# A change to a kernel

A Trainium2 kernel in raw Bass. Each change is traced through the code before it is run; then its result is given, and at the end why.

## The inputs

The reference program's inputs, by name, type and shape:

~~~text
L0_attn_a_x: float32 [16, 512, 128]
L0_attn_a_w_in: float32 [384, 128]
L0_attn_a_b_in: float32 [384]
L0_attn_a_w_out: float32 [128, 128]
L0_attn_a_b_out: float32 [128]
L0_attn_b_Wqkv: float32 [384, 128]
L0_attn_b_Wo: float32 [128, 128]
L0_attn_b_log_xi: float32 [16]
L0_attn_b_pi_gate_logit: float32 [16]
L0_attn_b_e_gate_logit: float32 [16]
L0_ffn_gate_w: float32 [16, 128]
L0_ffn_Wg: float32 [16, 256, 128]
L0_ffn_Wu: float32 [16, 256, 128]
L0_ffn_Wd: float32 [16, 128, 256]
L0_ffn_Ws_g: float32 [256, 128]
L0_ffn_Ws_u: float32 [256, 128]
L0_ffn_Ws_d: float32 [128, 256]
~~~

## The kernel

This version passes the check below. Parts that the changes do not touch are left out, as marked.

~~~python
from contextlib import ExitStack
import math
import numpy as np
import concourse.bass as bass
from concourse import mybir
F32 = mybir.dt.float32
BF16 = mybir.dt.bfloat16
U32 = mybir.dt.uint32
I32 = mybir.dt.int32
ALU = mybir.AluOpType
ACT = mybir.ActivationFunctionType
AX = mybir.AxisListType
P = 128
B, N, D = 16, 512, 128
H, DH = 16, 8
T = N // P
# ... lines 17 to 19 left out
MASKED = -1.0e30
STRIDE_A, SEG_A = 4, 64
SLOT = 64
# ... lines 23 to 29 stand in the diff
        return
    eng.wait_ge(sem, value)
def need_apart(eng, sem, value, least):
    if isinstance(value, int):
        return need(eng, sem, value)
    at = eng.to_reg(value)
    eng.wait_ge(sem, least)
    eng.wait_ge(sem, at)
class Count:
    def __init__(self, sem, per_turn):
        self.sem, self.per_turn = sem, per_turn
    def turn(self, i):
        self.base, self.n = self.per_turn * i, 0
    def add(self, ins):
        ins.then_inc(self.sem, 1)
        self.n += 1
    def wait(self, eng):
        eng.wait_ge(self.sem, self.base + self.n)
    def wait_apart(self, eng):
        need_apart(eng, self.sem, self.base + self.n, self.n)
    def end(self, what):
        assert self.n == self.per_turn, (what, self.n, self.per_turn)
def live(m, count):
    return not isinstance(m, int) or 0 <= m < count
def pipeline(eng, body, count, peel, drain):
    for n in range(peel):
        body(n, n % 2, n // 2)
    with eng.Fori(peel // 2, count // 2) as j:
        body(2 * j, 0, j)
        body(2 * j + 1, 1, j)
    for n in range(count, count + drain):
        body(n, n % 2, n // 2)
def moe_block(nc, tag, src, dst, xn_dram, gate_w, w_exp, w_sh, wd_sh):
# ... lines 63 to 66 left out
    with ExitStack() as ctx:
        def sb(name, shape, dt=F32):
            return ctx.enter_context(nc.sbuf_tensor(f"{tag}_{name}", shape, dt))
        def sem(name):
            return ctx.enter_context(nc.semaphore(f"{tag}_{name}"))
        ps = ctx.enter_context(nc.psum_tensor(f"{tag}_ps", [P, 8, 512], F32))
        ident = sb("ident", [P, P])
# ... lines 74 to 83 left out
        xnT = sb("xnT", [P, 2, N])
# ... lines 85 to 105 left out
        pool_setup = sem("pool_setup")
        vchain = sem("vchain")
# ... lines 108 to 176 left out
        def _(pool):
            nc.gpsimd.memset(ident[:], 0.0).then_inc(pool_setup, 1)
            nc.gpsimd.memset(expo[:], -0.5).then_inc(pool_setup, 1)
            nc.gpsimd.iota(roff_i[:], [[0, 1]], base=0, channel_multiplier=1).then_inc(pool_setup, 1)
            pool.wait_ge(pool_setup, 3)
            nc.gpsimd.affine_select(out=ident[:], in_=ident[:], compare_op=ALU.not_equal, fill=1.0, base=0,
                                    pattern=[[-1, P]], channel_multiplier=1).then_inc(pool_setup, 1)
# ... lines 184 to 210 left out
        def _(act):
            def shared_step(n, s, half):
# ... lines 213 to 216 left out
                nc.scalar.activation(xnT[:, s, :], ps[:, 0, :], ACT.Copy).then_inc(xnT_ready, 1)
                for j in range(FJ):
                    act.wait_ge(gu_done, FJ * n + j + 1)
                    need(act, h_ready, FJ * (n - 1) + j + 1)
                    nc.scalar.activation(gel[:, j, :], ps[:, 2 + 2 * j, :], ACT.Gelu).then_inc(gelu_done, 1)
# ... lines 222 to 224 left out
            def expert_step(n, s, half):
# ... lines 226 to 229 left out
                nc.scalar.activation(xgT[:, s, :].rearrange("p (a c) -> p a c", a=2), ps[:, 0:2, :], ACT.Copy)\
                    .then_inc(xgT_ready, 1)
                for u in range(UNITS):
# ... lines 233 to 235 left out
                    elif n == 0:
                        act.wait_ge(h_ready, FJ * B)
                    nc.scalar.activation(gel[:, u % 2, :], ps[:, 2 + 2 * (u % 2), :], ACT.Gelu).then_inc(e_gelu, 1)
            pipeline(act, expert_step, E, 2, 0)
        @block.tensor
        def _(pe):
            pe.wait_ge(pool_setup, 4)
            pe.wait_ge(consts_loaded, 48)
            def shared_step(n, s, half):
# ... lines 245 to 251 left out
                if live(m, B):
                    pe.wait_ge(h_ready, FJ * (m + 1))
                    need(pe, y_ready, m - 1)
                    for t in range(T):
                        for j in range(FJ):
                            last = nc.tensor.matmul(ps[:, 6 + ms, t * D:(t + 1) * D],
# ... lines 258 to 260 left out
                if live(n, B):
                    pe.wait_ge(xnT_ready, n + 1)
                    need(pe, logits_read, n)
                    for t in range(T):
                        last = nc.tensor.matmul(ps[:, 1, t * E:(t + 1) * E], xnT[:, s, t * P:(t + 1) * P], gw[:],
                                                start=True, stop=True)
                    last.then_inc(logits_done, 1)
                    for j in range(FJ):
                        need(pe, h_ready, FJ * (n - 1) + j + 1)
                        for half_w in range(2):
                            last = nc.tensor.matmul(ps[:, 2 + 2 * j + half_w, :],
                                                    wsh[:, half_w * FE + j * P:half_w * FE + (j + 1) * P],
                                                    xnT[:, s, :], start=True, stop=True)
# ... lines 274 to 276 left out
            for g in range(2):
                for t in range(T):
                    last = nc.tensor.transpose(ps[:, g, t * P:(t + 1) * P], pr[:, g, t, :], ident[:])
            last.then_inc(rows_turned, 1)
            pe.wait_ge(top_ready, 1)
            for g in range(2):
                nc.tensor.transpose(ps[:, 2, g * P:(g + 1) * P],
                                    topd[:, g, :, :].rearrange("p a c -> p (a c)"), ident[:])
                last = nc.tensor.transpose(ps[:, 3, g * P:(g + 1) * P],
                                           posd[:, g, :, :].rearrange("p a c -> p (a c)"), ident[:])
            last.then_inc(top_turned, 1)
            def expert_step(n, s, half):
                if live(n, E):
# ... lines 290 to 293 left out
                    for k in range(PAIRS):
                        last = nc.tensor.transpose(ps[:, k // 4, (k % 4) * P:(k % 4 + 1) * P], xg[:, s, k, :],
                                                   ident[:])
                    last.then_inc(e_turned, 1)
                m, ms = n - 1, 1 - s
                if live(m, E):
                    pe.wait_ge(e_h, UNITS * (m + 1))
                    need(pe, eo_ready, m)
                    for k in range(PAIRS):
                        for j in range(FJ):
                            last = nc.tensor.matmul(ps[:, 6 + k // 4, (k % 4) * D:(k % 4 + 1) * D],
# ... lines 305 to 308 left out
                if live(n, E):
                    pe.wait_ge(xgT_ready, n + 1)
                    pe.wait_ge(w_loaded[s], 16 * (half + 1))
                    for u in range(UNITS):
# ... lines 313 to 315 left out
                        for half_w in range(2):
                            last = nc.tensor.matmul(ps[:, 2 + 2 * (u % 2) + half_w, :],
# ... lines 318 to 322 left out
        def _(dve):
            chain = Count(vchain, 2 * T)
            def shared_step(n, s, half):
                if live(n, B):
                    chain.turn(n)
                    dve.wait_ge(x_loaded, 16 * (n + 1))
                    for t in range(T):
                        chain.add(nc.vector.bn_stats(stats[:, s, t, :], xr[:, bass.ds(n * T + t, 1), :]
                                                     .rearrange("p a d -> p (a d)")))
                    chain.wait_apart(dve)
                    for t in range(T):
                        chain.add(nc.vector.bn_aggr(mv[:, s, t, :], stats[:, s, t, :]))
                    chain.wait(dve)
# ... lines 336 to 345 left out
                    chain.end("normalisation")
                m, ms = n - 1, 1 - s
                if live(m, B):
                    dve.wait_ge(logits_done, m + 1)
                    nc.vector.tensor_copy(lg[:, bass.ds(m * T, T), :],
                                          ps[:, 1, 0:T * E].rearrange("p (t e) -> p t e", e=E))\
                        .then_inc(logits_read, 1)
                    need(dve, down_done, m - 1)
                    for j in range(FJ):
                        dve.wait_ge(gelu_done, FJ * m + j + 1)
                        nc.vector.tensor_tensor(hT[:, ms, j, 0:512], gel[:, j, :], ps[:, 3 + 2 * j, :], ALU.mult)\
                            .then_inc(h_ready, 1)
                m, ms = n - 2, s
                if live(m, B):
# ... lines 360 to 362 left out
                    nc.vector.tensor_tensor(y[:, ms, :, :], ps[:, 6 + ms, :].rearrange("p (t d) -> p t d", d=D),
                                            xr[:, bass.ds(m * T, T), :], ALU.add).then_inc(y_ready, 1)
            pipeline(dve, shared_step, B, 4, 2)
            at = [2 * T * B]
            def link(ins):
                ins.then_inc(vchain, 1)
                at[0] += 1
                dve.wait_ge(vchain, at[0])
# ... lines 371 to 385 left out
            dve.wait_ge(pool_setup, 4)
# ... lines 387 to 391 left out
            link(nc.vector.tensor_copy(rows[:], ps[:, 0:2, :]))
            for r in range(CAP // 8):
                at8 = slice(8 * r, 8 * r + 8)
                for g in range(2):
                    last = nc.vector.max(top[:, g, at8], rows[:, g, :])
                    last.then_inc(vchain, 1)
                    at[0] += 1
                for g in range(2):
                    dve.wait_ge(vchain, at[0] - 1 + g)
                    nc.vector.max_index(pos[:, g, at8], top[:, g, at8], rows[:, g, :]).then_inc(vchain, 1)
                at[0] += 2
                if r < CAP // 8 - 1:
                    for g in range(2):
                        dve.wait_ge(vchain, at[0] - 1 + g)
                        nc.vector.match_replace(rows[:, g, :], top[:, g, at8], rows[:, g, :], -1.0)\
                            .then_inc(vchain, 1)
                    at[0] += 2
                dve.wait_ge(vchain, at[0])
# ... lines 410 to 416 left out
            for g in range(2):
                for a in range(2):
                    rows_a = slice(a * CAP, (a + 1) * CAP)
                    for bank, out in ((2, weight), (3, tok_v)):
                        v = ps[rows_a, bank, g * P:(g + 1) * P].rearrange("p (k a e) -> p a e k", a=2, e=E)
# ... lines 422 to 424 left out
            def expert_step(n, s, half):
                m, ms = n - 1, 1 - s
                if live(m, E):
# ... lines 428 to 430 left out
                    for c in range(2):
                        last = nc.vector.tensor_tensor(
                            eo[:, ms, 4 * c:4 * c + 4, :], ps[:, 6 + c, :].rearrange("p (k d) -> p k d", d=D),
# ... lines 434 to 436 left out
                if live(n, E):
                    need(dve, e_down, n - 1)
                    for u in range(UNITS):
                        a, j = u // FJ, u % FJ
                        dve.wait_ge(e_gelu, UNITS * n + u + 1)
                        nc.vector.tensor_tensor(hT[:, s, j, a * 512:(a + 1) * 512], gel[:, u % 2, :],
                                                ps[:, 3 + 2 * (u % 2), :], ALU.mult).then_inc(e_h, 1)
            pipeline(dve, expert_step, E, 4, 2)
class Step:
    def __init__(self, i, odd, now, before, filled0, read0, first_slot, least=None):
        self.i, self.odd, self.now, self.before = i, odd, now, before
        self.filled0, self.read0, self.first_slot = filled0, read0, first_slot
        self.least = least or self
        self.uses = [u for u in now if u[1]]
        self.uses_before = [u for u in before if u[1]]
        self.at = {label: k for k, (label, _) in enumerate(self.uses)}
    def slot(self, label):
        return (self.first_slot + self.at[label]) % 3
    def filled(self, label):
        return self.filled0 + self.at[label] + 1
    def read(self, label):
        k = self.at[label]
        reader = self.uses[k][1]
        return reader, self.read0[reader] + sum(r == reader for _, r in self.uses[:k + 1])
    def read_before(self, label):
        k = [u[0] for u in self.uses_before].index(label)
        reader = self.uses_before[k][1]
        return reader, self.read0[reader] - sum(r == reader for _, r in self.uses_before[k + 1:])
    def freed(self, label):
        k = self.at[label] - 3
        if k >= 0:
            return self.read(self.uses[k][0])
        if len(self.uses_before) + k >= 0:
            return self.read_before(self.uses_before[k][0])
        return None
def attention_block(nc, tag, src, dst, turns, w_qkv, w_o, causal_tiles, bias=None, gates=None, keep=None):
# ... lines 473 to 478 stand in the diff
    for half in range(2):
        for t in range(T):
            n_keys = P * len(seen(t))
            pitch = {128: 128, 256: 256}.get(n_keys, 512)
# ... lines 483 to 485 left out
    for s in range(SETS):
        heads = range(4 * s, 4 * s + 4)
        if whole:
# ... lines 489 to 493 left out
    where = {(h, k): (g, col) for g, parts in enumerate(exp_groups) for h, k, col in parts}
    NG, NM = len(exp_groups), len(max_groups)
    GS = NG // SETS
    RING = 2 * GS
    max_half, exp_half = NM // 2, NG // 2
    split_at, turn_at = (9, 14) if whole else (4, 7)
    LEAD = 3
    def events(i):
        x, m, e, f = (0 <= i + d < turns for d in (2, 1, 0, -1))
        out = []
        def add(stage, *named):
            if stage:
# ... lines 506 to 534 stand in the diff
        return out
    loop_pairs = max(0, (turns - 4) // 2)
    def counts(i):
        uses = [r for _, r in events(i) if r]
        return {"filled": len(uses), **{r: uses.count(r) for r in ("act", "dve")}}
    def step_of(i):
        before = [counts(j) for j in range(-2, i)]
        total = {key: sum(c[key] for c in before) for key in ("filled", "act", "dve")}
        return Step(i, i % 2, events(i), events(i - 1), total["filled"], total, total["filled"] % 3)
    def step_in_loop(n, odd):
        least, full = step_of(2 + odd), counts(2)
        ahead = {key: least.read0[key] + 2 * full[key] * (n - 1) for key in full}
        assert 2 * full["filled"] % 3 == 0
        return Step(2 * n + odd, odd, least.now, least.before, ahead["filled"], ahead, least.first_slot, least)
    def run(eng, work):
# ... lines 550 to 552 left out
        if loop_pairs:
            with eng.Fori(1, 1 + loop_pairs) as n:
# ... lines 555 to 558 left out
    with ExitStack() as ctx:
        def sb(name, shape, dt=F32):
            return ctx.enter_context(nc.sbuf_tensor(f"{tag}_{name}", shape, dt))
        def sem(name):
            return ctx.enter_context(nc.semaphore(f"{tag}_{name}"))
# ... lines 564 to 570 stand in the diff
        wo = sb("wo", [P, D])
        xr = sb("xr", [P, turns * T, D])
        stats = sb("stats", [P, T, 6])
# ... lines 574 to 578 left out
        xnT = sb("xnT", [P, T * P])
        qkv = sb("qkv", [P, 2, T, 3 * D])
        rest = sb("rest", [P, 2, T, D])
        stk = sb("stk", [P, 2, 2, T * H, SLOT], BF16)
# ... lines 583 to 592 stand in the diff
        y = sb("y", [P, T, D])
        consts_loaded = sem("consts_loaded")
        pool_setup = sem("pool_setup")
# ... lines 596 to 599 left out
        vchain = sem("vchain")
# ... lines 601 to 605 left out
        psum_filled = sem("psum_filled")
        psum_read = {"act": sem("psum_read_by_scalar"), "dve": sem("psum_read_by_vector")}
        v_copied = sem("v_copied")
# ... lines 609 to 615 stand in the diff
        y_free = sem("y_free")
        kept = sem("kept")
        y_stored = sem("y_stored")
        if whole:
            lin = sb("lin", [P, 3, H])
            gts = sb("gts", [P, 3, H])
            pos_i = sb("pos_i", [P, T], I32)
            posf = sb("posf", [P, T])
            freq = sb("freq", [P, DH // 2])
            th0 = sb("th0", [P, T, DH // 2])
            th = sb("th", [P, T, H, DH // 2])
            turnsf = sb("turnsf", [P, T * H * DH // 2])
            ang = sb("ang", [P, T * H * DH // 2])
            cs = sb("cs", [P, 2, T, 2, H * DH // 2])
            rot = sb("rot", [P, T, 2 * D])
            tmp = sb("tmp", [P, 4, T, D])
            dec = sb("dec", [P, T * H])
            decr = sb("decr", [P, 2, T * H])
        else:
            brow = sb("brow", [1, 4 * D])
            ones1 = sb("ones1", [1, P])
# ... lines 637 to 651 stand in the diff
                sp.dma_start(xr[:, bass.ds(j * T, T), :], src(j)).then_inc(x_loaded, 16)
            load(0)
            sp.dma_start(wqkv[:], w_qkv).then_inc(consts_loaded, 16)
            sp.dma_start(wo[:], w_o).then_inc(consts_loaded, 16)
            if whole:
                for c in range(3):
                    sp.dma_start(lin[:, c, :], gates[c].unsqueeze(0).to_broadcast([P, H]))\
# ... lines 659 to 664 left out
            def work(step):
                i = step.i
                for label, _ in step.now:
# ... lines 668 to 671 left out
                    elif label == "proj":
                        wait_read(sp, step, "proj")
# ... lines 674 to 679 left out
        @block.gpsimd
        def _(pool):
            nc.gpsimd.memset(expo[:], -0.5).then_inc(pool_setup, 1)
# ... lines 683 to 690 stand in the diff
            nc.gpsimd.affine_select(out=mask_q[:], in_=mask_q[:], compare_op=ALU.is_ge, fill=MASKED, base=0,
# ... lines 692 to 705 stand in the diff
                    value = float(np.float32(math.pi) ** np.float32(1.0 - 2 * f / DH))
# ... lines 707 to 715 stand in the diff
                i, j, odd = step.i, step.i + 2, step.odd
                labels = [label for label, _ in step.now]
                if "aggregate" in labels:
# ... lines 719 to 729 stand in the diff
                        pool.wait_ge(setup_done, 1)
                    chain.turn(j)
                    wait_read(pool, step, "qkv1")
                    even, one = (qkv[:, odd, :, bass.ds(o, D, step=2)] for o in range(2))
                    cos, sin = (cs[:, c, :, :, :].rearrange("p t a x -> p t (a x)") for c in range(2))
                    for c, (a, b) in enumerate(((even, cos), (one, sin), (even, sin), (one, cos))):
                        chain.add(nc.gpsimd.tensor_tensor(tmp[:, c, :, :], a, b, ALU.mult))
                    chain.wait(pool)
                    need(pool, split_done, j)
                    nc.gpsimd.tensor_tensor(rot[:, :, bass.ds(0, D, step=2)], tmp[:, 0, :, :], tmp[:, 1, :, :],
                                            ALU.subtract)
# ... lines 741 to 753 stand in the diff
            if whole:
                act.wait_ge(consts_loaded, 80)
                nc.scalar.activation(gts[:, :, :], lin[:, :, :], ACT.Exp, scale=-1.0).then_inc(setup_act, 1)
                for c in range(2):
                    act.wait_ge(setup_chain, ANGLE_STEPS[c])
                    nc.scalar.activation(cs[:, c, :, 0, :], ang[:].rearrange("p (t x) -> p t x", t=T), ACT.Sin)
                    nc.scalar.activation(cs[:, c, :, 1, :], ang[:].rearrange("p (t x) -> p t x", t=T), ACT.Sin)\
                        .then_inc(setup_act, 1)
# ... lines 762 to 772 stand in the diff
                    act.wait_ge(psum_filled, step.filled(label))
                    if label[:3] == "exp":
                        g = int(label[3:])
                        if g % GS == 0:
                            need(act, pv_done, SETS * i + g // GS - 1)
                        nc.scalar.activation(pT[:, g % RING, :], here, ACT.Exp, scale=SCALE)\
                            .then_inc(psum_read["act"], 1)
                    elif label[:3] == "qkv":
                        c = int(label[3:])
                        if c == 0:
                            need(act, v_copied, i + 1)
                            need(act, split_done, i + 1)
                        nc.scalar.activation(qkv[:, odd, 2 * c:2 * c + 2, :],
                                             here.rearrange("p (a x) -> p a x", a=2)[:, :, 0:3 * D],
                                             ACT.Copy).then_inc(psum_read["act"], 1)
                    elif label == "oT":
                        nc.scalar.activation(oT[:], here[:, 0:T * P], ACT.Copy).then_inc(psum_read["act"], 1)
                    else:
                        out, turn = {"k0": (kT, odd), "k1": (kT, 1 - odd), "r0": (qT, odd), "r1": (qT, odd)}[label]
                        c = int(label[1])
                        nc.scalar.activation(out[:, turn, 4 * c:4 * c + 4, :],
                                             here.bitcast(BF16).rearrange("p (a x) -> p a x", a=4),
                                             ACT.Copy).then_inc(psum_read["act"], 1)
            run(act, work)
        @block.tensor
        def _(pe):
            pe.wait_ge(pool_setup, POOL_SETUP[whole])
            pe.wait_ge(consts_loaded, 80 if whole else 48)
# ... lines 801 to 839 stand in the diff
                            for t in range(T):
                                at = ((pair % 4) * T + t) * P
                                last = nc.tensor.transpose(
                                    out.bitcast(BF16)[:, at:at + P],
# ... lines 844 to 855 stand in the diff
                            nc.tensor.matmul(out[:, col:col + n_keys], side(qT, 1 - odd, h, ROWS1, t * P, P),
                                             side(kT, 1 - odd, h, ROWS1, seen(t)[0] * P, n_keys),
                                             start=True, stop=False)
                            diag = col + n_keys - P
# ... lines 860 to 869 stand in the diff
                                             side(qT, odd, h, ROWS2, k * P, n_q), start=True, stop=False)
                            last = nc.tensor.matmul(out[:, col:col + P], identb[:], mask_k[:], start=False, stop=True)
                    elif kind == "xnT":
                        need_apart(pe, xn_ready, i + 3, least + 3)
# ... lines 874 to 881 stand in the diff
                            last = nc.tensor.matmul(part, xnT[:, t * P:(t + 1) * P], wqkv[:], start=True, stop=whole)
# ... lines 883 to 901 stand in the diff
                            if not whole:
                                last = nc.tensor.matmul(part, ones1[:], brow[0:1, 3 * D:4 * D],
# ... lines 904 to 907 left out
        def _(dve):
            if whole:
                at = [0]
                def link(ins):
                    ins.then_inc(setup_chain, 1)
                    at[0] += 1
                    dve.wait_ge(setup_chain, at[0])
# ... lines 915 to 917 left out
                dve.wait_ge(pool_setup, POOL_SETUP[whole])
                link(nc.vector.tensor_copy(posf[:], pos_i[:]))
                link(nc.vector.tensor_tensor(gts[:, 0, :], gts[:, 0, :], gts[:, 2, :], ALU.mult))
                dec_v = dec[:].rearrange("p (t h) -> p t h", h=H)
                link(nc.vector.tensor_tensor(dec_v, posf[:].unsqueeze(2).to_broadcast([P, T, H]),
                                             gts[:, 0:1, :].to_broadcast([P, T, H]), ALU.mult))
                link(nc.vector.tensor_scalar(dec[:], dec[:], 1.0 / SCALE, None, ALU.mult))
                k_dec = [[stk[:, turn, 1, :, DECAY_AT + c] for c in range(3)] for turn in range(2)]
# ... lines 926 to 931 left out
                link(nc.vector.tensor_tensor(th0[:, :, :], posf[:].unsqueeze(2).to_broadcast([P, T, DH // 2]),
                                             freq[:].unsqueeze(1).to_broadcast([P, T, DH // 2]), ALU.mult))
                for t in range(T):
                    link(nc.vector.tensor_tensor(th[:, t, :, :], th0[:, t:t + 1, :].to_broadcast([P, H, DH // 2]),
                                                 gts[:, 1, :].unsqueeze(2).to_broadcast([P, H, DH // 2]), ALU.mult))
# ... lines 937 to 939 left out
                for c, quarter in enumerate((0.25, 0.0)):
# ... lines 941 to 949 left out
                    assert at[0] == ANGLE_STEPS[c], at
                dve.wait_ge(setup_act, 3)
# ... lines 952 to 958 stand in the diff
                source = rot if whole else qkv[:, step.odd, :, :]
                def part(c, n):
                    return stk[:, step.odd, c, :, n * DH:(n + 1) * DH].rearrange("p (t h) e -> p t h e", h=H)
                def whole_value(c):
                    return source[:, :, c * D:(c + 1) * D].rearrange("p t (h e) -> p t h e", e=DH)
                def left(c):
                    return rest[:, c, :, :].rearrange("p t (h e) -> p t h e", e=DH)
                if c_step == 0:
                    if whole:
                        dve.wait_ge(rotated, step.i + 3)
                    else:
                        wait_read(dve, step, "qkv1")
                    if "r1" in step.at:
                        dve.wait_ge(psum_filled, step.filled("r1"))
                    for c in range(2):
                        chain.add(nc.vector.tensor_copy(part(c, 0), whole_value(c)))
                elif c_step == 1:
                    chain.wait(dve)
                    for c in range(2):
                        chain.add(nc.vector.tensor_tensor(left(c), whole_value(c), part(c, 0), ALU.subtract))
                elif c_step == 2:
                    chain.wait(dve)
                    for c in range(2):
                        chain.add(nc.vector.tensor_copy(part(c, 4), left(c)))
                else:
                    chain.wait(dve)
# ... lines 985 to 991 stand in the diff
                    return xr[:, bass.ds(j * T + t, 1), :].rearrange("p a d -> p (a d)")
                for label, reader in step.now:
                    if label == "stats":
                        chain.turn(j)
                        dve.wait_ge(x_loaded, 16 * (j + 1))
# ... lines 997 to 1003 stand in the diff
                        nc.vector.tensor_scalar(ve[:], mv[:, :, 1], EPS, None, ALU.add).then_inc(var_ready, 1)
                    elif label == "xn":
                        dve.wait_ge(rstd_ready, j + 1)
                        for t in range(T):
                            last = nc.vector.tensor_scalar(xn[:, t, :], tile(t), mv[:, t, 0:1], rstd[:, t:t + 1],
                                                           ALU.subtract, ALU.mult)
# ... lines 1010 to 1015 stand in the diff
                        wait_read(dve, step, f"max{NM - 1}")
                        neg_chain.add(nc.vector.tensor_scalar(mrest[:, 0, :], mx[:], -1.0, None, ALU.mult))
# ... lines 1018 to 1026 left out
                        neg_chain.end("maximum")
                    if reader != "dve":
# ... lines 1029 to 1031 left out
                    if label[:3] == "max":
                        t, h0, heads, n_keys, pitch = max_groups[int(label[3:])]
                        nc.vector.tensor_reduce(
                            mx[:, t * H + h0:t * H + h0 + heads].rearrange("p (x a) -> p a x", a=2),
                            here.rearrange("p (a x k) -> p a x k", a=2, k=pitch)[:, :, :, 0:n_keys],
                            AX.X, ALU.max).then_inc(psum_read["dve"], 1)
                    elif label == "xnT":
                        nc.vector.tensor_copy(xnT[:], here[:, 0:T * P]).then_inc(psum_read["dve"], 1)
                    elif label in ("q0", "q1"):
                        c, turn = (0, odd) if label == "q0" else (1, 1 - odd)
                        nc.vector.tensor_copy(qT[:, turn, 4 * c:4 * c + 4, :],
                                              here.bitcast(BF16).rearrange("p (a x) -> p a x", a=4))\
                            .then_inc(psum_read["dve"], 1)
                    elif label == "sums":
                        sums = here.rearrange("p (a x) -> p a x", a=2)[:, :, 0:T // 2 * H * (DH + 1)]\
                            .rearrange("p a (x e) -> p a x e", e=DH + 1)
                        sum_chain.turn(i - 1)
                        sum_chain.add(nc.vector.reciprocal(osum[:, :, :], sums[:, :, :, DH]))
                        sum_chain.wait(dve)
                        nc.vector.tensor_tensor(on[:, :, :].rearrange("p (a t) (h e) -> p a (t h) e", a=2, e=DH),
                                                sums[:, :, :, 0:DH],
                                                osum[:, :, :].unsqueeze(3).to_broadcast([P, 2, T // 2 * H, DH]),
                                                ALU.mult).then_inc(psum_read["dve"], 1)
                    elif label == "proj":
                        dve.wait_ge(y_free, i)
                        nc.vector.tensor_tensor(y[:, :, :], here[:, 0:T * D].rearrange("p (t d) -> p t d", d=D),
                                                xr[:, bass.ds((i - 1) * T, T), :], ALU.add)\
                            .then_inc(psum_read["dve"], 1)
# ... lines 1060 to 1099 left out
~~~

## The check

Each version is built for the chip and then run in the instruction-level simulator with its race detector on. The run must end, and the outputs must be finite and agree with the reference within bounds. A version can fail by a data race, a semaphore race, a deadlock, NaN or inf, wrong values, a read of memory that it has not written, or a refusal by the build. The simulator fills memory that was never written with NaN and refuses most reads of bytes that still belong to an earlier tile. The race detector takes semaphore waits and drains, with what follows from them, as order. Queue order serves between TensorE's matmuls and transposes, except in the row-tile case below; on another engine it does not order a compute instruction's write after an earlier compute instruction's read, whatever the distance. It also counts as data races, when nothing orders them, two engines on one PSUM bank and 32-partition quadrant, reads included; two matmuls from different row tiles of one tiling mode into one bank and quadrant; and two Pool instructions in which different Q7 cores both read or both write the same 16 partitions, the cores being counted from each operand's start partition. A wait on an engine's compute instruction covers its earlier compute instructions. Most reads of SBUF or PSUM bytes last written under another tensor's name are refused, padding included.

## Change 1, to the kernel above

~~~diff
--- before.py
+++ after.py
@@ -23,7 +23,7 @@
 DECAY_AT, MAX_AT = 6 * DH, 6 * DH + 3
 ROWS1, ROWS2 = MAX_AT, MAX_AT + 3
 ANGLE_STEPS = (25, 32)
-POOL_SETUP = {True: 21, False: 19}
+POOL_SETUP = {True: 26, False: 24}
 SCALE = 1.0 / math.sqrt(DH)
 def need(eng, sem, value):
     if isinstance(value, int) and value <= 0:
@@ -473,6 +473,8 @@
     whole = causal_tiles
     SETS = H // 4
     WIDE = P // 4
+    BANKS = ((0, 1, 2), (3,))
+    bank_of = {s: b for b, sets in enumerate(BANKS) for s in sets}
     seen = (lambda t: range(t + 1)) if whole else (lambda t: range(t, t + 1))
     askers = (lambda k: range(k, T)) if whole else (lambda k: range(k, k + 1))
     max_groups = []
@@ -506,29 +508,36 @@
                 out.extend(named)
         def max_group(g):
             add(m and g < NM, (f"max{g}", "dve"))
-        add(m, ("k1", "act"), ("q1", "dve"))
         max_group(0)
         add(x, ("stats", None))
+        add(f, ("pv30", None), ("ot0", None))
         max_group(1)
         add(x, ("aggregate", None))
-        add(e, ("r0", "act"), ("r1", "act"))
-        add(f, ("pv3", None))
+        add(f, ("pv31", None))
+        add(e, ("r0", "act"))
+        add(f, ("pv32", None))
         max_group(2)
         add(x, ("xn", None))
+        add(f, ("pv33", None))
         for g in range(NG):
             add(e, (f"exp{g}", "act"))
             max_group(g + LEAD)
-            add(f and g == 0, ("ot3", None))
+            add(f and g == 0, ("ot1", None))
+            add(m and g == (1 if whole else 0), ("k1", "act"))
+            add(m and g == (2 if whole else 0), ("q1", "dve"))
+            add(e and g == (4 if whole else 1), ("r1", "act"))
             add(f and g == 1, ("sums", "dve"))
             add(x and g == 1, ("xnT", "dve"))
             add(f and g == 3, ("oT", "act"))
-            add(x and g == 2, ("qkv0", "act"), ("qkv1", "act"))
+            add(x and g == 2, ("qkv0", "act"))
+            add(x and g == 3, ("qkv1", "act"))
             add(f and g == 4, ("proj", "dve"))
             for s in range(SETS - 1):
-                add(e and g == GS * (s + 1) + 1, (f"pv{s}", None))
-                add(e and g == min(GS * (s + 1) + 3, NG - 1), (f"ot{s}", None))
+                for k in range(T):
+                    add(e and g == GS * (s + 1) + 1 + (k if whole else 0), (f"pv{s}{k}", None))
             for c in range(4):
                 add(x and g == min(split_at + c, NG - 1), (f"split{c}", None))
+            add(x and g == min(split_at + 4, NG - 1), ("stack", None))
             add(x and g == turn_at, ("k0", "act"))
             add(x and g == min(turn_at + 1, NG - 1), ("q0", "dve"))
         add(m, ("negative_max", None))
@@ -564,7 +573,7 @@
         ps = ctx.enter_context(nc.psum_tensor(f"{tag}_ps", [P, 8, 512], F32))
         ident = sb("ident", [P, P])
         identb = sb("identb", [P, P], BF16)
-        select = sb("select", [P, 4, DH + 1])
+        select = sb("select", [P, 3, 4, DH + 1])
         mask_q = sb("mask_q", [P, P], BF16)
         mask_k = sb("mask_k", [P, P], BF16)
         wqkv = sb("wqkv", [P, 3 * D])
@@ -583,10 +592,11 @@
         qT = sb("qT", [P, 2, H // 2, T * P], BF16)
         kT = sb("kT", [P, 2, H // 2, T * P], BF16)
         v1 = sb("v1", [P, T, H, WIDE])
+        v1_sets = [(4 * s, (DH + 1) * (s % 3)) for s in range(SETS)]
         mx = sb("mx", [P, T * H])
         mrest = sb("mrest", [P, 2, T * H])
         pT = sb("pT", [P, RING, 1024])
-        ot = sb("ot", [P, SETS, T * P])
+        ot = sb("ot", [P, 2, T * P])
         osum = sb("osum", [P, 2, T * H // 2])
         on = sb("on", [P, T, D])
         oT = sb("oT", [P, T * P])
@@ -609,7 +619,7 @@
         pool_chain = sem("pool_chain")
         rotated = sem("rotated")
         split_done = sem("split_done")
-        stack_ready = sem("stack_ready")
+        stack_ready = {"act": sem("q_stack_ready"), "dve": sem("k_stack_ready")}
         neg_max_ready = sem("neg_max_ready")
         pv_done = sem("pv_done")
         ot_copied = sem("ot_copied")
@@ -637,15 +647,9 @@
         block = ctx.enter_context(nc.Block())
         def slot(k):
             return ps[:, 2 * k:2 * k + 2, :].rearrange("p a c -> p (a c)")
-        def wait_for(eng, found, least, apart):
-            if found is None:
-                return
-            if apart:
-                need_apart(eng, psum_read[found[0]], found[1], least[1])
-            else:
-                eng.wait_ge(psum_read[found[0]], found[1])
-        def wait_read(eng, step, label, apart=False):
-            wait_for(eng, step.read(label), step.least.read(label), apart)
+        def wait_read(eng, step, label):
+            reader, count = step.read(label)
+            eng.wait_ge(psum_read[reader], count)
         @block.sync
         def _(sp):
             def load(j):
@@ -683,8 +687,9 @@
             nc.gpsimd.memset(ident[:], 0.0).then_inc(pool_setup, 1)
             nc.gpsimd.memset(mask_q[:], 0.0).then_inc(pool_setup, 1)
             nc.gpsimd.memset(mask_k[:], 0.0).then_inc(pool_setup, 1)
+            nc.gpsimd.memset(stk[:, :, :, :, DECAY_AT:SLOT].rearrange("p a b n s -> p (a b n) s"), 0.0)\
+                .then_inc(pool_setup, 1)
             nc.gpsimd.memset(v1[:], 0.0).then_inc(pool_setup, 1)
-            nc.gpsimd.memset(stk[:], 0.0).then_inc(pool_setup, 1)
             pool.wait_ge(pool_setup, 6)
             nc.gpsimd.affine_select(out=ident[:], in_=ident[:], compare_op=ALU.not_equal, fill=1.0, base=0,
                                     pattern=[[-1, P]], channel_multiplier=1).then_inc(pool_setup, 1)
@@ -692,14 +697,18 @@
                                     pattern=[[-1, P]], channel_multiplier=1).then_inc(pool_setup, 1)
             nc.gpsimd.affine_select(out=mask_k[:], in_=mask_k[:], compare_op=ALU.is_ge, fill=MASKED, base=0,
                                     pattern=[[1, P]], channel_multiplier=-1).then_inc(pool_setup, 1)
-            nc.gpsimd.memset(v1[:, :, :, DH:DH + 1], 1.0).then_inc(pool_setup, 1)
+            for h, c in v1_sets:
+                nc.gpsimd.memset(v1[:, :, h:h + 4, c + DH:c + DH + 1], 1.0).then_inc(pool_setup, 1)
             for turn in range(2):
                 nc.gpsimd.memset(stk[:, turn, 0, :, DECAY_AT:DECAY_AT + 3], 1.0).then_inc(pool_setup, 1)
                 nc.gpsimd.memset(stk[:, turn, 1, :, MAX_AT:MAX_AT + 3], 1.0).then_inc(pool_setup, 1)
-            pool.wait_ge(pool_setup, 14)
+            pool.wait_ge(pool_setup, 17)
             nc.gpsimd.tensor_copy(identb[:], ident[:]).then_inc(pool_setup, 1)
-            nc.gpsimd.tensor_copy(select[:], ident[:].rearrange("p (j c) -> p j c", c=WIDE)[:, :, 0:DH + 1])\
-                .then_inc(pool_setup, 1)
+            for n in range(3):
+                c = (DH + 1) * n
+                nc.gpsimd.tensor_copy(select[:, n, :, :],
+                                      ident[:].rearrange("p (j c) -> p j c", c=WIDE)[:, :, c:c + DH + 1])\
+                    .then_inc(pool_setup, 1)
             if whole:
                 nc.gpsimd.iota(pos_i[:], [[P, T]], base=0, channel_multiplier=1).then_inc(pool_setup, 1)
                 for f in range(DH // 2):
@@ -707,9 +716,9 @@
                     nc.gpsimd.memset(freq[:, f:f + 1], value).then_inc(pool_setup, 1)
             else:
                 nc.gpsimd.memset(ones1[:], 1.0).then_inc(pool_setup, 1)
-                pool.wait_ge(pool_setup, 17)
+                pool.wait_ge(pool_setup, 22)
                 nc.gpsimd.memset(mask_q[SEG_A:P, 0:SEG_A], MASKED).then_inc(pool_setup, 1)
-                pool.wait_ge(pool_setup, 18)
+                pool.wait_ge(pool_setup, 23)
                 nc.gpsimd.memset(mask_k[0:SEG_A, SEG_A:P], MASKED).then_inc(pool_setup, 1)
             chain = Count(pool_chain, 4)
             def work(step):
@@ -719,11 +728,12 @@
                     pool.wait_ge(var_ready, j + 1)
                     nc.gpsimd.tensor_tensor(rstd[:], ve[:], expo[:], ALU.pow).then_inc(rstd_ready, 1)
                 if "exp0" in labels:
-                    if "pv3" in labels:
+                    if "pv33" in labels:
                         need_apart(pool, pv_done, SETS * i, SETS * step.least.i)
-                    for t in range(T):
-                        last = nc.gpsimd.tensor_copy(v1[:, t, :, 0:DH],
-                                                     qkv[:, odd, t, 2 * D:3 * D].rearrange("p (h e) -> p h e", e=DH))
+                    for h, c in v1_sets:
+                        last = nc.gpsimd.tensor_copy(v1[:, :, h:h + 4, c:c + DH],
+                                                     qkv[:, odd, :, 2 * D + h * DH:2 * D + (h + 4) * DH]
+                                                     .rearrange("p t (h e) -> p t h e", e=DH))
                     last.then_inc(v_copied, 1)
                 if "qkv1" in labels and whole:
                     if isinstance(i, int) and i == -2:
@@ -741,13 +751,6 @@
                     nc.gpsimd.tensor_tensor(rot[:, :, bass.ds(1, D, step=2)], tmp[:, 2, :, :], tmp[:, 3, :, :],
                                             ALU.add).then_inc(rotated, 1)
                     chain.end("rotation")
-                if "split3" in labels:
-                    need_apart(pool, split_done, j + 1, step.least.i + 3)
-                    for c, copies in ((1, ((0, 3), (0, 5), (4, 1))), (0, ((0, 1), (0, 2), (4, 3)))):
-                        for a, b in copies:
-                            last = nc.gpsimd.tensor_copy(stk[:, odd, c, :, b * DH:(b + 1) * DH],
-                                                         stk[:, odd, c, :, a * DH:(a + 1) * DH])
-                    last.then_inc(stack_ready, 1)
             run(pool, work)
         @block.scalar
         def _(act):
@@ -762,11 +765,16 @@
             def work(step):
                 i, odd = step.i, step.odd
                 for label, reader in step.now:
+                    if label == "stack":
+                        act.wait_ge(split_done, i + 3)
+                        for a, b in ((0, 1), (0, 2), (4, 3)):
+                            last = nc.scalar.activation(stk[:, odd, 0, :, b * DH:(b + 1) * DH],
+                                                        stk[:, odd, 0, :, a * DH:(a + 1) * DH], ACT.Copy)
+                        last.then_inc(stack_ready["act"], 1)
                     if label[:2] == "ot":
-                        s = int(label[2:])
-                        done = SETS * i + s + 1 if s < SETS - 1 else SETS * i
-                        act.wait_ge(pv_done, done)
-                        nc.scalar.activation(ot[:, s, :], ps[:, 6 + s % 2, :], ACT.Copy).then_inc(ot_copied, 1)
+                        b = int(label[2:])
+                        act.wait_ge(pv_done, SETS * (i - 1) + BANKS[b][-1] + 1)
+                        nc.scalar.activation(ot[:, b, :], ps[:, 6 + b, :], ACT.Copy).then_inc(ot_copied, 1)
                     if reader != "act":
                         continue
                     here = slot(step.slot(label))
@@ -801,39 +809,54 @@
             def side(x, turn, h, rows, c0, n):
                 r0 = SLOT * (h % 2)
                 return x[r0:r0 + rows, turn, h // 2, c0:c0 + n]
+            def wait_reads(step, *uses):
+                for reader in psum_read:
+                    found = [(use(step.least)[1], use) for use in uses
+                             if use(step.least) is not None and use(step.least)[0] == reader]
+                    if found:
+                        count, use = max(found, key=lambda x: x[0])
+                        need_apart(pe, psum_read[reader], use(step)[1], count)
             def work(step):
                 i, odd, least = step.i, step.odd, step.least.i
                 for label, reader in step.now:
                     if label[:2] == "pv":
-                        s = int(label[2:])
-                        if s < SETS - 1:
-                            done, ahead = SETS * i + s, SETS * least + s
-                            wait_read(pe, step, f"exp{GS * (s + 1) - 1}", True)
+                        s, k = int(label[2]), int(label[3])
+                        if k > 0:
+                            pass
+                        elif s < SETS - 1:
+                            wait_reads(step, lambda x: x.read(f"exp{GS * (s + 1) - 1}"))
                         else:
-                            done, ahead = SETS * i - 1, SETS * least - 1
-                            wait_for(pe, step.read_before(f"exp{NG - 1}"),
-                                     step.least.read_before(f"exp{NG - 1}"), True)
-                        if s == 0:
+                            wait_reads(step, lambda x: x.read_before(f"exp{NG - 1}"))
+                        if s == 0 and k == 0:
                             need_apart(pe, v_copied, i + 1, least + 1)
-                        need_apart(pe, ot_copied, done - 1, ahead - 1)
-                        for k in range(T):
-                            for h in range(4 * s, 4 * s + 4):
-                                g, col = where[h, k]
-                                n_q, row = len(askers(k)) * P, WIDE * (h % 4)
-                                last = nc.tensor.matmul(ps[row:row + WIDE, 6 + s % 2, k * P:k * P + n_q],
-                                                        v1[:, k, h, :], pT[:, g % RING, col:col + n_q],
-                                                        start=(k == 0 or not whole), stop=(k == T - 1 or not whole),
-                                                        tile_position=(0, row))
-                        last.then_inc(pv_done, 1)
+                            need_apart(pe, ot_copied, 2 * i, 2 * least)
+                        b = bank_of[s]
+                        for h in range(4 * s, 4 * s + 4):
+                            g, col = where[h, k]
+                            n_q, row = len(askers(k)) * P, WIDE * (h % 4)
+                            last = nc.tensor.matmul(ps[row:row + WIDE, 6 + b, k * P:k * P + n_q],
+                                                    v1[:, k, h, :], pT[:, g % RING, col:col + n_q],
+                                                    start=(s == BANKS[b][0] and k == 0),
+                                                    stop=(s == BANKS[b][-1] and k == T - 1),
+                                                    tile_position=(0, row))
+                        if k == T - 1:
+                            last.then_inc(pv_done, 1)
                     if not reader:
                         continue
                     out = slot(step.slot(label))
-                    wait_for(pe, step.freed(label), step.least.freed(label), True)
+                    needed = {"max0": [lambda x: x.read_before("k0"), lambda x: x.read_before("q0")],
+                              f"max{max_half}": [lambda x: x.read("k1"), lambda x: x.read("q1")],
+                              "exp0": [lambda x: x.read("r0")], f"exp{exp_half}": [lambda x: x.read("r1")],
+                              "qkv0": [lambda x: x.read("xnT")], "oT": [lambda x: x.read("sums")],
+                              "proj": [lambda x: x.read("oT")]}.get(label, [])
+                    wait_reads(step, lambda x: x.freed(label), *needed)
                     kind, number = label.rstrip("0123456789"), int("0" + label.lstrip("abcdefghijklmnopqrstuvwxyzTN"))
                     if kind in ("k", "q", "r"):
                         turn = 1 - odd if label in ("k1", "q1") else odd
                         if label == "k0":
-                            need_apart(pe, stack_ready, i + 3, least + 3)
+                            need_apart(pe, stack_ready["dve"], i + 3, least + 3)
+                        if label == "q0":
+                            need_apart(pe, stack_ready["act"], i + 3, least + 3)
                         if label == "r0":
                             need_apart(pe, neg_max_ready, i + 1, least + 1)
                         for pair in range(4 * number, 4 * number + 4):
@@ -844,12 +867,6 @@
                                     stk[:, turn, int(kind == "k"), t * H + 2 * pair:t * H + 2 * pair + 2, :]
                                     .rearrange("p a s -> p (a s)"), identb[:])
                     elif kind == "max":
-                        if number == 0:
-                            for needed in ("k0", "q0"):
-                                wait_for(pe, step.read_before(needed), step.least.read_before(needed), True)
-                        if number == max_half:
-                            wait_read(pe, step, "k1", True)
-                            wait_read(pe, step, "q1", True)
                         t, h0, heads, n_keys, pitch = max_groups[number]
                         for h in range(h0, h0 + heads):
                             col = 512 * (h % 2) + pitch * ((h - h0) // 2)
@@ -860,10 +877,6 @@
                             last = nc.tensor.matmul(out[:, diag:diag + P], identb[:], mask_q[:],
                                                     start=False, stop=True)
                     elif kind == "exp":
-                        if number == 0:
-                            wait_read(pe, step, "r0", True)
-                        if number == exp_half:
-                            wait_read(pe, step, "r1", True)
                         for h, k, col in exp_groups[number]:
                             n_q = len(askers(k)) * P
                             nc.tensor.matmul(out[:, col:col + n_q], side(kT, odd, h, ROWS2, k * P, P),
@@ -874,8 +887,6 @@
                         for t in range(T):
                             last = nc.tensor.transpose(out[:, t * P:(t + 1) * P], xn[:, t, :], ident[:])
                     elif kind == "qkv":
-                        if number == 0:
-                            wait_read(pe, step, "xnT", True)
                         for a in range(2):
                             t = 2 * number + a
                             part = out[:, 512 * a:512 * a + 3 * D]
@@ -883,19 +894,18 @@
                             if not whole:
                                 last = nc.tensor.matmul(part, ones1[:], brow[0:1, 0:3 * D], start=False, stop=True)
                     elif kind == "sums":
-                        need_apart(pe, ot_copied, SETS * i, SETS * least)
-                        for s in range(SETS):
+                        need_apart(pe, ot_copied, 2 * i, 2 * least)
+                        for b, sets in enumerate(BANKS):
                             for t in range(T):
-                                at = 512 * (t // 2) + ((t % 2) * H + 4 * s) * (DH + 1)
-                                last = nc.tensor.matmul(out[:, at:at + 4 * (DH + 1)], ot[:, s, t * P:(t + 1) * P],
-                                                        select[:].rearrange("p j e -> p (j e)"),
-                                                        start=True, stop=True)
+                                at = 512 * (t // 2) + ((t % 2) * H + 4 * sets[0]) * (DH + 1)
+                                last = nc.tensor.matmul(out[:, at:at + 4 * len(sets) * (DH + 1)],
+                                                        ot[:, b, t * P:(t + 1) * P],
+                                                        select[:, 0:len(sets), :, :]
+                                                        .rearrange("p s j e -> p (s j e)"), start=True, stop=True)
                     elif kind == "oT":
-                        wait_read(pe, step, "sums", True)
                         for t in range(T):
                             last = nc.tensor.transpose(out[:, t * P:(t + 1) * P], on[:, t, :], ident[:])
                     elif kind == "proj":
-                        wait_read(pe, step, "oT", True)
                         for t in range(T):
                             part = out[:, t * D:(t + 1) * D]
                             last = nc.tensor.matmul(part, oT[:, t * P:(t + 1) * P], wo[:], start=True, stop=whole)
@@ -952,7 +962,8 @@
                 nc.vector.tensor_copy(decr[:, 1, 0:1], decr[:, 0, 0:1]).then_inc(setup_done, 1)
             else:
                 dve.wait_ge(pool_setup, POOL_SETUP[whole])
-            chain = Count(vchain, 2 * T + 6)
+            PARTS_CHAIN = 2 * T + 6
+            chain = Count(vchain, PARTS_CHAIN)
             neg_chain = Count(max_chain, 4)
             sum_chain = Count(sums_chain, 1)
             def parts_step(step, c_step):
@@ -985,7 +996,6 @@
                     for c, n in ((0, 5), (1, 2)):
                         last = nc.vector.tensor_tensor(part(c, n), left(c), part(c, 4), ALU.subtract)
                     last.then_inc(split_done, 1)
-                    chain.end("norm and parts")
             def work(step):
                 i, j, odd = step.i, step.i + 2, step.odd
                 def tile(t):
@@ -997,7 +1007,7 @@
                         for t in range(T):
                             chain.add(nc.vector.bn_stats(stats[:, t, :], tile(t)))
                     elif label == "aggregate":
-                        need_apart(dve, vchain, chain.base + chain.n, (2 * T + 6) * (step.least.i + 2) + chain.n)
+                        need_apart(dve, vchain, chain.base + chain.n, PARTS_CHAIN * (step.least.i + 2) + chain.n)
                         for t in range(T):
                             chain.add(nc.vector.bn_aggr(mv[:, t, :], stats[:, t, :]))
                         chain.wait(dve)
@@ -1010,6 +1020,13 @@
                         last.then_inc(xn_ready, 1)
                     elif label[:5] == "split":
                         parts_step(step, int(label[5:]))
+                    elif label == "stack":
+                        dve.wait_ge(split_done, j + 1)
+                        for a, b in ((0, 3), (0, 5), (4, 1)):
+                            last = nc.vector.tensor_copy(stk[:, odd, 1, :, b * DH:(b + 1) * DH],
+                                                         stk[:, odd, 1, :, a * DH:(a + 1) * DH])
+                        last.then_inc(stack_ready["dve"], 1)
+                        chain.end("norm and parts")
                     elif label == "negative_max":
                         q_max = [stk[:, 1 - odd, 0, :, MAX_AT + c] for c in range(3)]
                         neg_chain.turn(i + 1)
~~~

### Trace

1. The diff, in order.
- `POOL_SETUP` 21/19 becomes 26/24.
- `BANKS`/`bank_of`: sets 0–2 go to PSUM bank 6, set 3 to bank 7.
- `events`: `k1`, `q1`, `r1`, `qkv1` move later; `pv` is split per key tile; `ot` becomes `ot0`/`ot1`; `stack` is new.
- `select` grows to [P,3,4,9], `ot` shrinks to 2, `v1_sets` is new.
- `stack_ready` splits in two; `wait_for` goes.
- Pool setup: `stk` zeroed only from column 48, `v1` ones per set, three `select` copies.
- Pool work: `v1` copied per set; the `split3` block is removed.
- ACT and DVE take over the stack copies. ACT `ot` waits are renumbered.
- PE: `wait_reads` merges waits; pv, sums and the stack waits are rewritten.
- DVE: `chain.end` moves to `stack`.

2. Setup counts. expo, ident, mask_q, mask_k, stk, v1 make 6, matching the wait on 6. Three affine_selects give 9, four `v1` ones 13, four `stk` ones 17, matching the wait on 17. identb is 18 and the selects 21. For `whole`, iota makes 22 and the four `freq` memsets 26. Otherwise ones1 is 22, mask_q 23, mask_k 24, with waits at 22 and 23. All agree.

3. Are all of `stk`'s 64 columns written before a transpose? For c=0, the splits write parts 0, 4, 5 and ACT writes 1, 2, 3. For c=1, the splits write 0, 4, 2 and DVE writes 3, 5, 1. That is columns 0–47; the memset covers 48–63. `k0` waits `stack_ready["dve"]` and `q0` waits `stack_ready["act"]`, each at i+3. One increment per step from i=-2 gives exactly i+3.

4. Who orders the ACT stack copies? `act.wait_ge(split_done, i + 3)` comes after split3 of item i+2; DVE waits `split_done` at j+1, the same number. The next write of that turn's parts is split0 two steps later, which waits `psum_filled` of `r1`. PE filled it after waiting both stack semaphores, so the reads of parts 0 and 4 are finished. `r1` (g=4 or 1) precedes split0 (g=9 or 4) in the event list.

5. Moved transposes. The max groups of heads 8–15 start at `max_half`. The pitches and PSUM slot width suggest 22 max groups and 20 exp groups for `whole`, and 8 and 8 otherwise; the grouping lines are partly left out. For `whole`, k1 and q1 come at g=1 and 2, max11 at g=8. Otherwise both come at g=0, and max4 follows at g=1. `r1` at g=4 precedes exp10; at g=1 it precedes exp4. `q1` overwrites qT of item i-1, whose last exp readers are earlier on PE, and DVE waits q1's fill. The negative maximum writes `stk[:, 1-odd, 0]` only after `max{NM-1}`, which PE issues after q1.

6. pv accumulation. For set 0, k=0, each of four heads starts in its own quadrant, clearing that bank × quadrant. In the `whole` case 512 columns are written, and later k add to a subrange. Otherwise k=0 writes 128 columns; k=1..3 find clear bits and overwrite, and sets 1 and 2 add. The Trainium skill's PSUM page gives exactly this rule: without first_mm, a set bit adds and a clear bit overwrites. Sets 0, 1, 2 occupy v1 columns 0–8, 9–17, 18–26, zero elsewhere, so sums do not mix. All 128 rows and 512 columns of both banks are written before `ot`.

7. Head order in sums. `select[:, n, j, e]` picks row 32j+9n+e. Bank 6 yields 3·4·9=108 columns for heads 0–11; bank 7 starts at 4·3·9=108 with n=0, where set 3's c is also 0. The order matches the old layout.

8. Banks 6 and 7 in time. At step i, pv33 brings `pv_done` to 4i; ot0 waits 4(i-1)+3, ot1 waits 4i. `ot_copied` then reaches 2i, which pv00 and sums wait for. For i=1: ot0 waits 3, ot1 waits 4, pv00 and sums wait 2. pv30 of the next step writes bank 7 after pv00's wait, which covered the older ot1. Overwriting `ot[:,0]` at step i+1 waits 4i+3, raised by set 2's pv, issued after sums of step i. No conflicting bank access remains.

9. The pT ring. exp at set s waits 4i+s-1. For `whole`, exp10 needs pv03 at g=9; exp15 needs pv13 at g=14. Otherwise exp4 needs set 0 at g=3, and exp6 needs set 1 at g=5. Set 0 needs 4i-1, the earlier item's set 2, and set 1 needs 4i, pv33 before exp0. Every wait points backward in the event order, so no cycle arises.

10. `wait_reads` keeps the largest count per reader, chosen on `least`. Loop counts of one reader shift equally, so the same choice holds at run time. The removed waits on k0, q0, k1, q1, r0, r1, xnT, sums and oT all reappear in `needed`.

11. The removed Pool block also removed its own wait on `split_done`. Does `v1`'s copy still follow ACT's write of `qkv`? For `whole`, the rotation waits `qkv1`. Otherwise, at i=0 neither pv33 nor the rotation waits. However, Pool's aggregate branch ran `pool.wait_ge(var_ready, j + 1)` at step -1 and again at step 0. That DVE instruction follows step -2's split0, which did `wait_read(dve, step, "qkv1")`. The order is therefore transitive through DVE. For i≥1, `pv_done` at 4i follows ACT's last exp of step i-1, itself after the qkv copy of step i-2. The suspicion closes, though only indirectly.

12. Same-engine write-after-read on DVE: split1 rewrites `rest`, read by the previous split3. The new DVE wait on `split_done` orders it. `v1` rewriting waits `pv_done` 4i; `qkv` rewriting waits `v_copied` and `split_done`. `chain.end` still sees 2T+6=14, before the next `stats` turn.

13. Operands: Pool touches only SBUF, with patterns up to four dimensions; the ACT stack copies are SBUF to SBUF. Column tiles share one row tile, so queue order serves on PE. `ot` loses 4 KiB and `select` adds 288 bytes per partition.

14. No fault was found. The riskiest access is Pool's read of `qkv` in the attention with `whole` false at its first item; `pool.wait_ge(var_ready, j + 1)` closes it through DVE's earlier wait. The left-out grouping lines keep some doubt. The forecast is a pass.

Verdict before the run: it passes the check (chance of passing: 86 in 100).

### Result

The version passed the check.

## Why change 1 passed

A near version produced NaN or inf:

~~~text
NonfiniteError: a_ps has 12288 nan elements, 4.6875%
~~~

From that version to this one:

~~~diff
--- before.py
+++ after.py
@@ -524,6 +524,6 @@
             max_group(g + LEAD)
             add(f and g == 0, ("ot1", None))
-            add(m and g == 1, ("k1", "act"))
-            add(m and g == (2 if whole else 1), ("q1", "dve"))
+            add(m and g == (1 if whole else 0), ("k1", "act"))
+            add(m and g == (2 if whole else 0), ("q1", "dve"))
             add(e and g == (4 if whole else 1), ("r1", "act"))
             add(f and g == 1, ("sums", "dve"))
@@ -688,5 +688,5 @@
             nc.gpsimd.memset(mask_q[:], 0.0).then_inc(pool_setup, 1)
             nc.gpsimd.memset(mask_k[:], 0.0).then_inc(pool_setup, 1)
-            nc.gpsimd.memset(stk[:, :, :, :, MAX_AT:SLOT].rearrange("p a b n s -> p (a b n) s"), 0.0)\
+            nc.gpsimd.memset(stk[:, :, :, :, DECAY_AT:SLOT].rearrange("p a b n s -> p (a b n) s"), 0.0)\
                 .then_inc(pool_setup, 1)
             nc.gpsimd.memset(v1[:], 0.0).then_inc(pool_setup, 1)
@@ -837,6 +837,6 @@
                             last = nc.tensor.matmul(ps[row:row + WIDE, 6 + b, k * P:k * P + n_q],
                                                     v1[:, k, h, :], pT[:, g % RING, col:col + n_q],
-                                                    start=(s == BANKS[b][0] and (k == 0 or not whole)),
-                                                    stop=(s == BANKS[b][-1] and (k == T - 1 or not whole)),
+                                                    start=(s == BANKS[b][0] and k == 0),
+                                                    stop=(s == BANKS[b][-1] and k == T - 1),
                                                     tile_position=(0, row))
                         if k == T - 1:
~~~

The easiest place to break it was the narrowed clearing of `stk`. The kernel before cleared all of it; here the memset covers only `DECAY_AT:SLOT`, columns 48 to 63. The splits and stack copies write parts 0 to 5, columns 0 to 47. Columns 48 to 50 of the key side get decay values through `k_dec` only under `whole`; in the other attention this memset is their only writer.

The near version began at `MAX_AT`, 51. Its message fits exactly: 12288 elements at 4.6875% make 262144, one slot read as 128 by 2048 BF16. A transposed head pair has 3 unwritten columns per head, 6 partitions of 2048, which is 12288. The read is likely ACT's copy of the first `k0` with `whole` false. The rule, never-written memory holds NaN, comes from the check.

The other differing lines, in two places, guard what that run did not reach (not run). With `k1` and `q1` at g == 1 outside `whole`, `max4` stands earlier in the list and, if `max_half` is 4, PE would wait for reads of fills it has not issued. On a chip, `start` on every k would clear the bank's bits, by the PSUM page, so set 1 would overwrite set 0's columns for k = 0 to 2.

On a chip. No chip run of this version is shown, and a pass in the simulator leaves that open.

The trace in hindsight. The forecast was right. Step 3 decided it: it asked whether all 64 columns are written and closed with "the memset covers 48–63", the line the near version lacked. It did not note that outside `whole` the key side's 48 to 50 have no other writer. Steps 5 and 6 closed the other two differences, the event order and the `start` flags. Step 5 rested partly on left-out grouping lines; its 22, 20, 8 and 8 groups fit the printed widths. The pass settles, for the check, the doubt that step 14 kept over those lines, and agrees with its closing of Pool's first read of `qkv`.

To carry over. When a whole-buffer memset is narrowed, list for each remaining column its writer in every configuration of the kernel, since a column written only under one flag is left unwritten under the other.
